# A change to a kernel

A Trainium2 kernel in raw Bass. Each change is traced through the code before it is run; then its result is given, and at the end why.

## The inputs

From the reference program:

~~~python
kernel_name = 'mk_flamingo_gated_d2_seqx_r8_3fdc34'
~~~

The reference program's inputs, by name, type and shape:

~~~text
x: float32 [4, 256, 256]
itok_BxS_13_99985: int32 [4, 256]
ctx_2048: float32 [4, 256, 256]
mask_BxSxS2_ff0: float32 [4, 256, 256]
g_xattn: float32 [2]
g_ffn: float32 [2]
L0_ffn_w_gate: float32 [1024, 256]
L0_ffn_w_up: float32 [1024, 256]
L0_ffn_w_down: float32 [256, 1024]
L1_xattn_wq: float32 [256, 256]
L1_xattn_bq: float32 [256]
L1_xattn_wk: float32 [256, 256]
L1_xattn_bk: float32 [256]
L1_xattn_wv: float32 [256, 256]
L1_xattn_bv: float32 [256]
L1_xattn_wo: float32 [256, 256]
L1_xattn_bo: float32 [256]
L1_ffn_positions: int32 [2, 128]
L1_ffn_ln1_w: float32 [256]
L1_ffn_ln2_w: float32 [256]
L1_ffn_q_w: float32 [3072, 256]
L1_ffn_kv_w: float32 [4160, 256]
L1_ffn_o_w: float32 [256, 2048]
L1_ffn_gate_w: float32 [16, 256]
L1_ffn_w1: float32 [16, 352, 256]
L1_ffn_w2: float32 [16, 256, 176]
L1_ffn_sh_gu_w: float32 [704, 256]
L1_ffn_sh_down_w: float32 [256, 352]
~~~

## The kernel

This version passes the check below. Parts that the changes do not touch are left out, as marked.

~~~python
import concourse.bass as bass
from concourse import mybir
from contextlib import ExitStack
P = 128
B, S, D = 4, 256, 256
T = B * S // P
TB = S // P
C = D // P
E0 = 4
VOCAB = 12500
F0 = 1024
FC = F0 // P
# ... lines 13 to 16 left out
E1, TOPK, I1 = 16, 4, 176
SHI = 2 * I1
ROUTED = E1 * I1 // P
CH = -(-(E1 * I1 + SHI) // P)
WCH = 4 * P + D
ROWS = CH * P
HALF = I1 // 2
EX = E1 + SHI // I1
BLOCKS = (B * S * TOPK + E1 * (P - 1)) // P
# ... lines 26 to 34 stand in the diff
XSCALE, WSCALE, QSCALE, HSCALE = 2.0 ** 6, 2.0 ** 8, 2.0 ** 6, 2.0 ** 2
ASCALE = HSCALE / (WSCALE * XSCALE) ** 2
YSCALE = 0.5 / (HSCALE * WSCALE)
def flamingo(nc, x, itok, ctxT, mask, gates, w_gate, w_up, w_down, wq, wkT, wvT, wo, bq, bk, bv, bo,
             ln1c, ln2c, qwT, kwT, vwT, owT, gate_wT, w_moe, ident_d, tri_d, sel_d, out):
    f32, bf16, fp16, i32 = mybir.dt.float32, mybir.dt.bfloat16, mybir.dt.float16, mybir.dt.int32
    ALU, ACT, AX = mybir.AluOpType, mybir.ActivationFunctionType, mybir.AxisListType
    ctx = ExitStack()
    with ctx:
        def sb(name, shape, dt=f32):
            return ctx.enter_context(nc.sbuf_tensor(name, shape, dt))
        def sem(name):
            return ctx.enter_context(nc.semaphore(name))
        xs = sb("xs", [P, T, D])
        hid = sb("hid", [P, T, D])
        arm = sb("arm", [P, 43008])
# ... lines 51 to 54 left out
        probs_at, scores_at = 30720, 34816
# ... lines 56 to 71 left out
        xT2 = armK[:, 12288:14336].bitcast(fp16).rearrange("p (k c n) -> p k c n", k=2, c=C)
        scores = arm[:, scores_at:scores_at + 8192].rearrange("p (r h s) -> p r h s", r=2, h=XH)
        vaug = arm[:, 16384:16384 + T * XH * XA].rearrange("p (t h a) -> p t h a", t=T, h=XH)
# ... lines 75 to 81 stand in the diff
        SB = (4, 7)
        xTf = front[:, 512:1024].rearrange("p (u n) -> p u n", u=TB)
        lnrow = front[:, 1024:1280]
        stg = front[:, 1280:2304].rearrange("p (r n) -> p r n", r=2)
        gu = arm[:, 14336:14336 + 4 * ROWS].bitcast(fp16).rearrange("p (l g k n) -> p l g k n", l=2, g=2, k=C)
        dn_at = probs_at - 2 * D
        dn = arm[0:HALF, dn_at:dn_at + 2 * D * EX].bitcast(fp16)
        def gu_part(l, k, at):
            return gu[:, l, :, k, bass.ds(at, I1)]
        def dn_part(l, half, at):
            return dn[:, bass.ds(at + 2 * D * l + D * half, D)]
        def dn_slot(s):
            return arm[0:HALF, dn_at + 2 * D * s:dn_at + 2 * D * s + 2 * D]
# ... lines 95 to 109 left out
        XB = 4
        xg = arm[:, 0:XB * XROW].rearrange("p (r n) -> p r n", r=XB)
        yb = arm[:, 1088:1088 + XB * D].rearrange("p (r n) -> p r n", r=XB)
        xgT = arm[:, 41984:43008].bitcast(fp16).rearrange("p (r l n) -> p r l n", r=XB, l=2)
# ... lines 114 to 126 stand in the diff
            PLACES["k", n] = PIECE * n, PIECE * (n - 1) if n else 8192
            PLACES["q", n] = 4096 + PIECE * n, 4096 + PIECE * (n - 1)
            PLACES["v", n] = probs_at + PIECE * n, probs_at + PIECE * (n - 1)
            PLACES["o", n] = 9216 + PIECE * n if n < 3 else probs_at + 3 * PIECE, 9216 + PIECE * (n - 1) if n else 7168
# ... lines 131 to 225 left out
        vv = sb("vv", [P, 2, E1])
        eq = front[:, 2304:2432].rearrange("p (u k e) -> p u k e", u=2, k=TOPK)
        rowsI = sb("rowsI", [P, T, TOPK], i32)
# ... lines 229 to 241 stand in the diff
        def halfs(i):
            return bank[i][:, :].bitcast(bf16)
        names = ("x0 x1 tok gates ctx wkv consts raw biases wqo late qw kw vw ow ow_last dn0 dn1 pad").split()
        ld = {n: sem("ld_" + n) for n in names}
        ld_mask = [sem(f"ld_mask{i}") for i in range(2)]
        ld_gu = [sem(f"ld_gu{i}") for i in range(2)]
        ld_x, st_y = [sem(f"ld_xg{i}") for i in range(XB)], [sem(f"st_y{i}") for i in range(XB)]
        ld_y, st_x = [sem(f"ld_y{i}") for i in range(5)], [sem(f"st_x{i}") for i in range(TOPK)]
        st_out = sem("st_out")
        vec_step, pow_in, pow_out = sem("vec_step"), sem("pow_in"), sem("pow_out")
        identb_ready, tg_ready, pool_made, trib_ready = (
            sem(n) for n in "identb_ready tg_ready pool_made trib_ready".split())
        vaug_zero, stage_zero, keys_zero, kproj, keys_staged, keys_T, keysT_ready, vproj, v_ready = (
            sem(n) for n in "vaug_zero stage_zero keys_zero kproj keys_staged keys_T keysT_ready vproj v_ready".split())
        wabs_ready, wsum_ready, ternary_ready, xwb_ready, xwT_psum, xwT_ready, diag_ready, swb_psum, swb_ready = (
            sem(n) for n in ("wabs_ready wsum_ready ternary_ready xwb_ready xwT_psum xwT_ready diag_ready swb_psum "
                             "swb_ready").split())
        a_h, a_hTp, a_z, a_zsel, a_th, a_gu, a_guTp, a_guTs, a_hTs, a_y, a_x1 = (
            sem("a_" + n) for n in "h hTp z zsel th gu guTp guTs hTs y x1".split())
        b_xq, b_xqTp, b_xqTs, b_gu, b_th, b_p, b_cols, b_scaled, b_q, b_qTp, b_qTs, b_d, b_x2 = (
            sem("b_" + n) for n in "xq xqTp xqTs gu th p cols scaled q qTp qTs d x2".split())
        c_xq, c_xqTp, c_xqTs, c_qp, c_qf, c_qhi, c_q, c_qTp, c_qTs, c_s, c_sm, c_nm, c_p, c_pTp, c_pTs = (
            sem("c_" + n) for n in "xq xqTp xqTs qp qf qhi q qTp qTs s sm nm p pTp pTs".split())
        c_pv, c_pvs, c_oT, c_o, c_oqTp, c_oqTs, c_op, c_biased, c_x3 = (
            sem("c_" + n) for n in "pv pvs oT o oqTp oqTs op biased x3".split())
        w_hi, w_lo, w_scaled = sem("w_hi"), sem("w_lo"), sem("w_scaled")
# ... lines 268 to 275 stand in the diff
        VO = {}
        def vo_step(i, late):
            b, h = divmod(i, NH)
# ... lines 279 to 299 left out
        HEAD = 6
        UNITS = ([("S", t, k) for t in range(HEAD) for k in range(2)] + [("R", r, 0) for r in range(BLOCKS)]
                 + [("S", t, k) for t in range(HEAD, T) for k in range(2)])
        UNIT = {u: n for n, u in enumerate(UNITS)}
        SUMS = [u[:2] for u in UNITS if u[0] == "R" or u[2] == 1]
# ... lines 305 to 347 left out
        block = ctx.enter_context(nc.Block())
        @block.sync
        def _(sp):
            sp.dma_start(xs[:, 0:2, :], x[:, 0:2, :]).then_inc(ld["x0"], 16)
            sp.dma_start(ctxT_sb[:, :, :], ctxT).then_inc(ld["ctx"], 16)
            sp.dma_start(xw[:, 0, :, :], wkT).then_inc(ld["wkv"], 16)
            sp.dma_start(xw[:, 1, :, :], wvT).then_inc(ld["wkv"], 16)
            for k, w in enumerate((w_gate, w_up, w_down)):
                sp.dma_start(wraw[:, k, :], w).then_inc(ld["raw"], 16)
            sp.dma_start(xs[:, 2:T, :], x[:, 2:T, :]).then_inc(ld["x1"], 16)
            sp.dma_start(tri[:, :], tri_d).then_inc(ld["late"], 16)
# ... lines 359 to 367 stand in the diff
                if t == T // 2 + 1:
                    sp.wait_ge(c_s, T * T // 2)
                    sp.dma_start(armK[:, 0:4096], kwT).then_inc(ld["kw"], 16)
            sp.wait_ge(c_s, T * T)
            sp.dma_start(armK[:, 4096:8192], qwT).then_inc(ld["qw"], 16)
            sp.wait_ge(c_pv, XG * T)
            sp.dma_start(arm[:, probs_at:probs_at + 4096], vwT).then_inc(ld["vw"], 16)
            sp.wait_ge(c_x3, T)
            sp.dma_start(armK[:, 9216:12288], owT[:, 0:3 * PIECE]).then_inc(ld["ow"], 16)
            for n in range(CH):
# ... lines 378 to 381 left out
                if n == 1:
                    sp.wait_ge(w_lo, SPLIT["v", PIECES - 1] + 1)
                    sp.dma_start(raw_piece("o", PIECES - 1), owT[:, 3 * PIECE:4 * PIECE]).then_inc(ld["ow_last"], 16)
            sp.wait_ge(w_lo, SPLIT["o", PIECES - 1] + 1)
            sp.wait_ge(d_vo, VO["V", B - 1, NV - 1] + 1)
            for s in range(EX):
                if s == DN_EARLY:
                    sp.wait_ge(d_a, B * NH)
                for half, lo, hi, p, c in dn_rows(s):
                    sp.dma_start(dn_slot(s + 2)[lo:hi, D * half:D * half + D],
                                 w_moe[p:p + hi - lo, WCH * c + 4 * P:WCH * c + WCH]).then_inc(
                                     ld["dn0" if s < DN_EARLY else "dn1"], 16)
            sp.wait_ge(e_made, 2)
            for r in range(BLOCKS):
                if r < TOPK:
# ... lines 397 to 404 stand in the diff
                for r in range(XB):
                    sp.wait_ge(st_y[r], 16 * len(range(r, last + 1, XB)))
                rows = ytab[TOPK * P * lo:TOPK * P * hi, :].rearrange("(t p k) n -> p t k n", p=P, k=TOPK)[:, :, k, :]
                sp.dma_start(arm[:, at:at + D * (hi - lo)].rearrange("p (t n) -> p t n", n=D),
                             rows).then_inc(ld_y[part], 16)
            for n, t in enumerate(VSUM):
                sp.wait_ge(e_out, n + 1)
                sp.dma_start(out[:, t, :], xs[:, t, :]).then_inc(st_out, 16)
            for t in PSUM:
                sp.wait_ge(e_pool_side, POOL_SIDE["sum", 3, t])
                sp.dma_start(out[:, t, :], xs[:, t, :]).then_inc(st_out, 16)
            sp.wait_ge(st_out, 16 * T)
        @block.gpsimd
        def _(pool):
            nc.gpsimd.memset(magic[:, :], MAGIC).then_inc(pool_made, 1)
            nc.gpsimd.memset(nhalf[:, :], -0.5).then_inc(pool_made, 1)
# ... lines 421 to 429 stand in the diff
            pool.wait_ge(pool_made, 7)
            nc.gpsimd.iota(eob[0:1, :], [[RANKS, E1]], base=0, channel_multiplier=0,
                           allow_small_or_imprecise_dtypes=True).then_inc(pool_made, 1)
# ... lines 433 to 439 stand in the diff
            nc.gpsimd.memset(onesb[:, :], 1.0).then_inc(pool_made, 1)
# ... lines 441 to 447 stand in the diff
                        nc.gpsimd.indirect_dma_start(
                            xtab, bass.IndirectOffsetOnAxis(ap=rowsI[:, TB * b + u, k:k + 1], axis=0), xrow[:, u, :],
                            None).then_inc(st_x[k], 16)
            def x_lo(t):
                pool.wait_ge(e_act_side, ACT_SIDE["hi", t])
                full = xTf[:, t % TB, :].rearrange("p (c n) -> p c n", c=C)
                hi, lo = (xT2[:, l, :, P * t:P * t + P] for l in range(2))
                nc.gpsimd.tensor_tensor(lo, full, hi, ALU.subtract).then_inc(e_pool_side, 1)
            def residual(b):
                for t in range(TB * b, TB * b + TB):
                    pool.wait_ge(e_act_side, ACT_SIDE["hs", t])
                    nc.gpsimd.tensor_tensor(xs[:, t, :], xs[:, t, :], hid[:, t, :], ALU.add).then_inc(e_pool_side, 1)
# ... lines 460 to 492 left out
            for u in range(TB):
                x_lo(TB * (B - 1) + u)
            residual(B - 1)
# ... lines 496 to 501 stand in the diff
                    None).then_inc(st_y[r % XB], 16)
            for t in PSUM:
                pool.wait_ge(e_ys, S_ORDER["S", t] + 1)
            for n, (part, t) in enumerate(POOL_SUMS):
                pool.wait_ge(e_act_side, ACT_SIDE["ys", part, t])
                if n >= len(PSUM):
                    pool.wait_ge(e_pool_side, POOL_SIDE["sum", *POOL_SUMS[n - len(PSUM)]])
                nc.gpsimd.tensor_tensor(xs[:, t, :], xs[:, t, :], yin(part, t), ALU.add).then_inc(e_pool_side, 1)
        @block.vector
        def _(dve):
            steps = [0]
            def run(ins):
                steps[0] += 1
                ins.then_inc(vec_step, 1)
            def settle():
                dve.wait_ge(vec_step, steps[0])
            def step(ins):
                run(ins)
                settle()
# ... lines 521 to 530 left out
            dve.wait_ge(ld["consts"], 16)
            V.tensor_copy(identb[:, :], ident[:, :]).then_inc(identb_ready, 1)
            V.tensor_copy(identh[:, :], ident[:, :]).then_inc(identb_ready, 1)
            dve.wait_ge(ld["x0"], 16)
            ln_stats(("A", 0), xs[:, 0, :], 1e-5)
            ln_stats(("A", 1), xs[:, 1, :], 1e-5)
            dve.wait_ge(ld["tok"], 16)
# ... lines 538 to 554 left out
            def keys(t):
                if t == 0:
                    dve.wait_ge(ld["biases"], 64)
# ... lines 558 to 563 left out
            def values(t):
                if t == 0:
                    dve.wait_ge(vaug_zero, 1 + XG)
                    dve.wait_ge(ld["biases"], 64)
# ... lines 568 to 577 left out
            def int8_weights():
                dve.wait_ge(ld["wqo"], 32)
# ... lines 580 to 597 left out
            def ternary(k):
                dst = (gub[:, 0, :, :], gub[:, 1, :, :], dnb[:, :, :])[k].rearrange("p c n -> p (c n)")
# ... lines 600 to 612 left out
            def zsel(t):
                dve.wait_ge(a_z, 2 * t + 2)
                step(V.tensor_scalar(zbuf, bank[0][:, 0:D], em[:, 0, t:t + 1], None, ALU.mult))
                for e in range(1, E0):
                    ins = V.scalar_tensor_tensor(zbuf, bank[e // 2][:, D * (e % 2):D * (e % 2) + D],
# ... lines 618 to 625 left out
            def x1(t):
                dve.wait_ge(a_y, t + 1)
                for e in range(E0):
                    ins = V.scalar_tensor_tensor(xs[:, t, :], bank[e // 2][:, D * (e % 2):D * (e % 2) + D],
# ... lines 630 to 699 left out
            def c_scores(t, k):
# ... lines 701 to 705 left out
                for i in range(2):
                    h = 2 * k + i
                    V.tensor_tensor_reduce(
                        out=scores[:, t % 2, h, :], in0=bank[SB[k % 2]][:, S * i:S * i + S], in1=maskt[:, t % 2, :],
                        scale=1.0, scalar=NEG, op0=ALU.add, op1=ALU.max,
                        accum_out=mxC[:, t % 2, h:h + 1]).then_inc(c_sm, 1)
# ... lines 712 to 734 left out
            def d_square(t):
                j = JOB["R", t]
                if t < TB:
                    dve.wait_ge(a_hTp, T)
# ... lines 739 to 746 stand in the diff
                                            accum_out=mv[:, j, 1:2]))
                V.tensor_scalar(powin[:, j:j + 1], mv[:, j, 1:2], 1e-6, None, ALU.add).then_inc(pow_in, 1)
            def d_scale(t):
                j = JOB["R", t]
                dve.wait_ge(pow_out, j + 1)
                V.tensor_scalar(hbuf[:, t % TB, :], hid[:, t, :], rstd[:, j:j + 1], None, ALU.mult).then_inc(d_xn, 1)
            def vo_read(key):
# ... lines 754 to 758 left out
                if kind in "TX":
                    if kind == "T":
                        if n == 0:
                            dve.wait_ge(ld["late"], 64)
                        if b >= 2:
                            dve.wait_ge(e_pool_side, POOL_SIDE["lo", TB * (b - 2) + u])
# ... lines 765 to 781 left out
                elif kind == "G":
                    both = p[:, 0:TB * E1].rearrange("p (u e) -> p u e", u=TB)
                    step(V.tensor_reduce(lg[:, :, 0, 8:9], both, AX.X, ALU.max, negate=True))
                    V.tensor_tensor(lg[:, :, 1, :], both, lg[:, :, 0, 8:9].broadcast_to([P, TB, E1]),
                                    ALU.add).then_inc(d_vofree, 1)
                elif kind == "R":
                    e_rank(b, n, p[:, 0:TB * E1].rearrange("p (u e) -> p u e", u=TB))
                elif kind == "N":
                    e_plan(n, p[:, 0:E1])
# ... lines 791 to 803 stand in the diff
                dve.wait_ge(d_vofree, n + 1)
                for u in range(TB):
                    run(V.max(m8[:, u, :], vv[:, u, :]))
                settle()
                run(V.tensor_scalar(rowsI[:, two, :], m8[:, :, 0:TOPK], 1.0, 0.0, ALU.subtract, ALU.max))
                step(V.tensor_tensor(eq[:, :, :, :], vv[:, :, None, :].broadcast_to([P, TB, TOPK, E1]),
                                     m8[:, :, 0:TOPK, None].broadcast_to([P, TB, TOPK, E1]), ALU.is_equal))
# ... lines 811 to 817 stand in the diff
                V.tensor_scalar(tiles, counts, 1.0 / P, (P - 0.5 - P / 2) / P, ALU.mult, ALU.add).then_inc(d_vofree, 1)
                dve.wait_ge(d_vofree, n + 1)
                step(V.tensor_scalar(tiles, tiles, MAGIC, None, ALU.add))
                step(V.tensor_scalar(tiles, tiles, MAGIC, 1.0, ALU.subtract, ALU.max))
                step(V.tensor_tensor(plan[:, 0:E1, :], tri16, tiles[:, None, :].broadcast_to([P, E1, E1]), ALU.mult))
                step(V.tensor_reduce(ends, plan[:, 0:E1, :], AX.X, ALU.add))
                step(V.tensor_scalar(after, ends, jcol[:, 0:1], None, ALU.is_le))
                run(V.tensor_reduce(pcol[:, 0:1], after, AX.X, ALU.add))
                step(V.tensor_tensor_reduce(out=junk[:, :], in0=after, in1=tiles, scale=1.0, scalar=0.0,
                                            op0=ALU.mult, op1=ALU.add, accum_out=pcol[:, 1:2]))
# ... lines 828 to 834 stand in the diff
                dve.wait_ge(e_made, 1)
            def split_lo(kind, n):
                hi, lo = split_out(kind, n)
# ... lines 838 to 840 left out
            for i in range(FRONT):
# ... lines 842 to 903 left out
                if i == 0:
                    dve.wait_ge(ld["x1"], 16)
# ... lines 906 to 941 left out
            def d_add(b):
                dve.wait_ge(d_op, NH * (b + 1))
                for u in range(TB):
                    ins = V.scalar_tensor_tensor(hid[:, TB * b + u, :], bank[7][:, D * u:D * u + D],
                                                 1 / (QSCALE * WSCALE), hid[:, TB * b + u, :], ALU.mult, ALU.add)
                    run(ins) if u < TB - 1 else ins.then_inc(d_added, 1)
# ... lines 948 to 955 left out
            def e_scale(t):
# ... lines 957 to 961 left out
                V.scalar_tensor_tensor(xrow[:, t % TB, 0:D], hid[:, t, :], rstd[:, j:j + 1], lnrow, ALU.mult,
                                       ALU.mult).then_inc(e_x2, 1)
            def ln_diagonals():
                V.tensor_scalar(tgy[:, :], tg[:, 3:4], YSCALE, None, ALU.mult).then_inc(trib_ready, 1)
                for c in range(C):
                    V.tensor_scalar(lnd[:, c, :], ident[:, :], ln2_sb[:, c:c + 1], None, ALU.mult).then_inc(trib_ready, 1)
            def e_route(b):
                mx8, ex, rest = lg[:, :, 0, :], lg[:, :, 1, :], lg[:, :, 2, :]
                dve.wait_ge(e_act_side, ACT_SIDE["exp", b])
# ... lines 971 to 978 left out
                V.tensor_scalar(kb[:, TB * b:TB * b + TB, :], rest, 0.0, None, ALU.is_lt).then_inc(e_w, 1)
            def e_weights(b):
# ... lines 981 to 986 left out
                dve.wait_ge(e_w, 2 * b + 1)
                if b + 1 < B:
                    step(V.tensor_tensor(kbs[:, b + 1, :], kbs[:, b, :], kb[:, TB * b, :], ALU.add))
                    V.tensor_tensor(kbs[:, b + 1, :], kbs[:, b + 1, :], kb[:, TB * b + 1, :], ALU.add).then_inc(e_w, 1)
                    dve.wait_ge(e_w, 2 * b + 2)
# ... lines 992 to 1029 left out
                    {11: e_route, 12: e_weights, 14: e_chosen}[h](b - 1)
                if b >= 1 and h == 4:
                    d_add(b - 1)
            def expert_x_lo(r):
# ... lines 1034 to 1045 stand in the diff
                dve.wait_ge(e_th, n + 1)
                step(V.scalar_tensor_tensor(g, g, 1.0, gate, ALU.add, ALU.mult))
                if n >= 2:
# ... lines 1049 to 1054 left out
            def shared_out(n):
                kind, t, k = UNITS[n]
                dve.wait_ge(e_dn, n + 1)
                dve.wait_ge(e_pool_side, POOL_SIDE["xs", t])
                V.scalar_tensor_tensor(xs[:, t, :], bank[6 + SUM[kind, t] % 2][:, 0:D], tgy[:, 0:1], xs[:, t, :], ALU.mult,
                                       ALU.add).then_inc(e_ys, 1)
            def combine(part, t):
# ... lines 1062 to 1067 left out
                ins = V.scalar_tensor_tensor(xs[:, t, :], yin(part, t), ws[:, t, k:k + 1], xs[:, t, :], ALU.mult, ALU.add)
                ins.then_inc(e_out, 1) if k == 0 else run(ins)
            for n in range(UNITS_N + 3):
# ... lines 1071 to 1074 left out
                if n == 1:
                    run(V.tensor_tensor(tri16, iota16[:, :, None].broadcast_to([P, E1, E1]),
                                        iota16[:, None, :].broadcast_to([P, E1, E1]), ALU.is_ge))
                if n in (4, 8, 9):
                    {4: e_route, 8: e_weights, 9: e_chosen}[n](B - 1)
                for key in LATE_AT.get(n, ()):
                    vo_read(key)
                if 3 <= n and UNITS[n - 3][0] == "S" and UNITS[n - 3][2] == 1:
# ... lines 1083 to 1089 stand in the diff
                    expert_a_lo(n - 1)
                if n >= UNITS_N:
                    for t in VSUM[2 * (n - UNITS_N):2 * (n - UNITS_N) + 2]:
# ... lines 1093 to 1097 left out
        @block.scalar
        def _(act):
            A = nc.scalar
            for dst, src, n in ((ident[:, :], ident_d, "consts"),
# ... lines 1102 to 1106 left out
                act.dma_start(dst, src).then_inc(ld[n], 16)
            act.wait_ge(ld["gates"], 16)
            A.activation(tg[:, :], gcol[:, :], ACT.Tanh).then_inc(tg_ready, 1)
            def copy(dst, src, s):
                A.copy(dst, src).then_inc(s, 1)
# ... lines 1112 to 1116 left out
            def a_tanh(t):
# ... lines 1118 to 1120 left out
                A.activation(ubuf, zbuf, ACT.Tanh, scale=0.5).then_inc(a_th, 1)
# ... lines 1122 to 1131 left out
            def b_tanh(t, j):
# ... lines 1133 to 1137 left out
                A.activation(thB[:, j, :], bank[0][:, :], ACT.Tanh, scale=cb[:, t, 3:4]).then_inc(b_th, 1)
# ... lines 1139 to 1143 left out
            def b_scale(t):
                act.wait_ge(b_cols, t + 1)
                A.activation(pB, pB, ACT.Identity, bias=magic[:, 0:1], scale=cb[:, t, 7:8]).then_inc(b_scaled, 1)
# ... lines 1147 to 1151 left out
            def c_query_hi(t):
# ... lines 1153 to 1159 left out
                copy(s[:, :, 0:2, :], rows[:, :, None, :].broadcast_to([P, XH, 2, XD]), c_qhi)
# ... lines 1161 to 1165 left out
            def c_exp(t, k):
                if k % 2 == 0:
                    act.wait_ge(c_nm, XG * t + k // 2 + 1)
                for h in range(2 * k, 2 * k + 2):
                    sc = scores[:, t % 2, h, :]
                    ins = A.activation(sc, sc, ACT.Exp, bias=nmC[:, t % 2, h:h + 1])
# ... lines 1172 to 1177 stand in the diff
            def c_oT_(t):
                act.wait_ge(c_pv, XG * (t + 1))
                if t >= 1:
# ... lines 1181 to 1195 left out
            def magnitudes():
                act.wait_ge(ld["raw"], 48)
                for k in range(3):
                    if k:
                        act.wait_ge(wabs_ready, k)
                    A.activation(wmag, wraw[:, k, :], ACT.Abs,
                                 accum_out=wsum[:, k:k + 1]).then_inc(wabs_ready, 1)
            def split_hi(kind, n):
                if kind in "kqv" and n == 0:
                    act.wait_ge(ld[kind + "w"], 16)
                if kind == "o":
                    act.wait_ge(ld["ow_last" if n == PIECES - 1 else "ow"], 16)
                if kind == "gu":
                    act.wait_ge(ld_gu[n % 2], 16 * (n // 2 + 1))
                if kind == "dn":
                    part = "dn0" if n < DN_EARLY else "dn1"
                    act.wait_ge(ld[part], DN_PARTS[part])
# ... lines 1213 to 1220 left out
                if kind == "dn":
                    raw = split_in(kind, n)
                    A.activation(raw, raw, ACT.Copy, scale=WSCALE).then_inc(w_scaled, 1)
                    act.wait_ge(w_scaled, n + 1)
                    copy(split_out(kind, n)[0], raw, w_hi)
                else:
                    A.activation(split_out(kind, n)[0], split_in(kind, n), ACT.Copy, scale=WSCALE).then_inc(w_hi, 1)
            a_hT(0)
            for i in range(FRONT):
# ... lines 1230 to 1285 left out
                if g and i == 1:
                    act.wait_ge(pool_made, 1)
# ... lines 1288 to 1305 left out
            def route_exp(b):
                act.wait_ge(d_vofree, VO["G", b, 0] + 1)
                A.activation(lg[:, :, 1, :], lg[:, :, 1, :], ACT.Exp, scale=1 / XSCALE).then_inc(e_act_side, 1)
            def x_hi(b):
# ... lines 1310 to 1313 left out
                for t in range(TB * b, TB * b + TB):
                    act.wait_ge(e_x2, t + 1)
                    A.activation(hid[:, t, :], hid[:, t, :], ACT.Copy, scale=tg[:, 3:4]).then_inc(e_act_side, 1)
            G = B * NH
            act.wait_ge(ternary_ready, 3)
            for i in range(STEPS):
                b, h = divmod(i, NH)
                if 4 <= i < G + 4:
# ... lines 1322 to 1325 left out
                    A.activation(attnT[:, g % 2, 0, :], bank[5][:, 0:S], ACT.Copy, scale=QSCALE).then_inc(d_ah, 1)
# ... lines 1327 to 1330 left out
                if i < G:
# ... lines 1332 to 1334 left out
                    A.activation(qk[:, i % 2, 0, :], bank[i % 2][:, :], ACT.Copy,
                                 scale=QSCALE / (XSCALE * WSCALE)).then_inc(d_qh, 1)
# ... lines 1337 to 1345 left out
                if 1 <= i < G + 1:
# ... lines 1347 to 1351 left out
                    A.activation(probD[:, r, 0:P], bank[2 + r][:, 0:P], ACT.Exp, bias=nmD[:, r, 0:1],
                                 scale=SCALE / QSCALE ** 2, accum_out=rsD[:, r, 0:1]).then_inc(d_e, 1)
                    A.activation(probD[:, r, P:3 * P], bank[2 + r][:, P:3 * P], ACT.Exp, bias=nmD[:, r, 1:2],
                                 scale=SCALE / QSCALE ** 2, accum_out=rsD[:, r, 1:2]).then_inc(d_e, 1)
                if i in SPLIT_AT:
                    split_hi(*SPLIT_AT[i])
            def expert_x_hi(r):
                act.wait_ge(e_xt, r + 1)
                if r >= XB:
                    act.wait_ge(e_gu, UNIT["R", r - XB, 0] + 1)
                A.activation(xgT[:, r % XB, 0, :], bank[3 + r % 2][:, 0:D], ACT.Copy,
                             scale=XSCALE).then_inc(e_xh, 1)
            def expert_tanh(n):
# ... lines 1365 to 1367 left out
                A.activation(thE[:, n % 2, :], bank[n % 3][:, 0:I1], ACT.Tanh,
                             scale=0.5 / (WSCALE * XSCALE)).then_inc(e_th, 1)
# ... lines 1370 to 1374 left out
            def expert_out(n):
                r = UNITS[n][1]
                act.wait_ge(e_dn, n + 1)
                if r >= XB:
                    act.wait_ge(st_y[r % XB], 16 * (r // XB))
                A.activation(yb[:, r % XB, :], bank[6 + SUM["R", r] % 2][:, 0:D], ACT.Copy,
                             scale=YSCALE).then_inc(e_yr, 1)
# ... lines 1382 to 1398 left out
            for part, t in POOL_SUMS:
                act.wait_ge(ld_y[part], 16)
                k = YIN[part][0]
                A.activation(yin(part, t), yin(part, t), ACT.Copy, scale=ws[:, t, k:k + 1]).then_inc(e_act_side, 1)
        @block.tensor
        def _(pe):
            M = nc.tensor.matmul
            Tr = nc.tensor.transpose
            def key_value(item):
                n = list(KV.values()).index(item)
                if n == 0:
                    pe.wait_ge(ld["wkv"], 32)
# ... lines 1411 to 1557 left out
            def vo_make(key):
# ... lines 1559 to 1568 left out
                if kind in "TX":
# ... lines 1570 to 1573 left out
                    pe.wait_ge(d_xn if kind == "T" else e_x2, t + 1)
# ... lines 1575 to 1580 left out
                elif kind == "G":
                    pe.wait_ge(d_vofree, VO["X", b, TB - 1] + 1)
                    pe.wait_ge(ld["late"], 64)
# ... lines 1584 to 1587 left out
                elif kind == "R":
                    pe.wait_ge(e_w, 2 * b + 1)
# ... lines 1590 to 1600 left out
                elif kind == "Q":
                    pe.wait_ge(e_made, 1)
# ... lines 1603 to 1633 left out
            pe.wait_ge(ld["ctx"], 16)
            a_zz(0)
            for i in range(FRONT):
# ... lines 1637 to 1660 left out
                if i == 0:
                    pe.wait_ge(wabs_ready, 3)
                    pe.wait_ge(pool_made, 3)
# ... lines 1664 to 1774 left out
            def expert_x(r):
                pe.wait_ge(ld_x[r % XB], 16 * (r // XB + 1))
# ... lines 1777 to 1784 left out
            def expert_index(r):
                why = "the plan clamps the expert of a block to 0..E1-1"
                _, (e,) = nc.values_load_multi_w_load_instructions(
                    ejI[0:1, r:r + 1], engines=(nc.tensor.engine,), min_val=0, max_val=E1 - 1,
                    skip_runtime_bounds_check_because=why)
# ... lines 1790 to 1823 left out
            def expert_down(n, e):
# ... lines 1825 to 1827 left out
                if k == 0 and group >= 2:
                    before, of = SUMS[group - 2]
# ... lines 1830 to 1864 left out
def kernel(**inputs):
# ... lines 1866 to 1880 left out
    expert = np.arange(ROUTED * P) // I1
# ... lines 1882 to 1885 left out
    pad = np.zeros((CH * P - E1 * I1 - SHI, D), np.float32)
    up = np.concatenate([w1[:, I1:, :].reshape(-1, D), sgu[SHI:], pad])
# ... lines 1888 to 1932 left out
~~~

## The check

Each version is built for the chip and then run in the instruction-level simulator with its race detector on. The run must end, and the outputs must be finite and agree with the reference within bounds. A version can fail by a data race, a semaphore race, a deadlock, NaN or inf, wrong values, a read of memory that it has not written, or a refusal by the build. The simulator fills memory that was never written with NaN and refuses most reads of bytes that still belong to an earlier tile.

## Change 1, to the kernel above

~~~diff
--- before.py
+++ after.py
@@ -26,9 +26,8 @@
 RANKS = B * S
 XROW = D + E1
 YROWS = B * S * TOPK
-BIG = 1 << 14
-PADS = 3
-PAD = (E1 * RANKS + P) // P // PADS
+PADS = 4
+TAIL = 2 * E1
 MAGIC = 12582912.0
 NEG = -3.0e38
 SCALE = float(QHD) ** -0.5
@@ -75,7 +74,7 @@
         probT = arm[:, probs_at:probs_at + 4096].rearrange("p (h l n) -> p h l n", h=XH, l=TB)
         wraw = arm[:, scores_at:scores_at + 6144].rearrange("p (k n) -> p k n", k=3)
         wmag = arm[:, scores_at + 6144:scores_at + 8192]
-        xw = arm[:, probs_at + 2048:probs_at + 4096].rearrange("p (k c n) -> p k c n", k=4, c=C)
+        xw = arm[:, probs_at + 3072:probs_at + 4096].rearrange("p (k c n) -> p k c n", k=2, c=C)
         vals = arm[:, scores_at:scores_at + 8192].rearrange("p (r l n) -> p r l n", r=2, l=TB)
         attnT = front[:, 0:512].bitcast(fp16).rearrange("p (r k n) -> p r k n", r=2, k=2)
         xrow = armW[:, 2560:2560 + TB * XROW].rearrange("p (u n) -> p u n", u=TB)
@@ -114,13 +113,13 @@
         thE = arm[:, 2624:2976].rearrange("p (r n) -> p r n", r=2)
         actE = arm[:, 2976:3328].rearrange("p (r n) -> p r n", r=2)
         aT = arm[0:HALF, 3328:3840].bitcast(fp16).rearrange("p (r l n) -> p r l n", r=2, l=2)
-        hot = arm[:, 6912:7680].rearrange("p (j e) -> p j e", e=E1)
         tri16 = arm[:, 7680:7936].rearrange("p (a b) -> p a b", a=E1)
         plan = arm[:, 7936:8208].rearrange("p (a b) -> p a b", b=E1)
         dplan = arm[:, 8208:8304].rearrange("p (a b) -> p a b", a=2)
         vvp = arm[:, 8304:8336].rearrange("p (a b) -> p a b", a=2)
         lnd = xTf[:, 0, :].rearrange("p (c n) -> p c n", c=C)
         PIECE = 4 * D
+        PAD_LOADS = E1 + TAIL // PADS
         PIECES = 4096 // PIECE
         PLACES = {}
         for n in range(PIECES):
@@ -229,13 +228,13 @@
         ws = sb("ws", [P, T, TOPK])
         iota16, eob, tok4, jcol = sb("iota16", [P, E1]), sb("eob", [P, E1], bf16), sb("tok4", [P, T]), sb("jcol", [P, 1])
         eqk, krow = front[:, 2432:2560].rearrange("p (u k e) -> p u k e", u=2, k=TOPK), sb("krow", [P, 2, E1])
-        tables = [arm[:, 11776 + 48 * k:11776 + 48 * k + 48] for k in range(5)]
-        ejf, dstf, ejI, rbI, dstI = tables[0], tables[1], *(w.bitcast(i32) for w in tables[2:])
-        pcol, spare, tgy = sb("pcol", [P, 8]), sb("spare", [P, XB]), sb("tgy", [P, 1])
+        tables = [arm[:, 11776 + 48 * k:11776 + 48 * k + 48] for k in range(3)]
+        ejI, rbI, dstI = (w.bitcast(i32) for w in tables[:3])
+        pcol, tgy = sb("pcol", [P, 8]), sb("tgy", [P, 1])
         junk = sb("junk", [P, E1])
-        padrow = hid[:, 6:8, :].rearrange("p a n -> p (a n)")[:, 0:XROW]
-        xtab = nc.dram_tensor("xtab", (E1 * RANKS + P, XROW), f32, kind="Internal").ap()
-        ytab = nc.dram_tensor("ytab", (YROWS + XB * P, D), f32, kind="Internal").ap()
+        padrow = arm[:, probs_at:probs_at + 2 * PADS * XROW].rearrange("p (m n) -> p m n", m=2 * PADS)
+        xtab = nc.dram_tensor("xtab", (E1 * RANKS + TAIL * P, XROW), f32, kind="Internal").ap()
+        ytab = nc.dram_tensor("ytab", (YROWS + 2 * PADS * P, D), f32, kind="Internal").ap()
         wqo = hid[:, 0:4, :].rearrange("p (k c) n -> p k c n", k=2)
         diag = hid[:, 4:6, :].rearrange("p a (i n) -> p (a i) n", i=2)
         bank = [ctx.enter_context(nc.psum_tensor(f"bank{i}", [P, 512], f32)) for i in range(8)]
@@ -268,8 +267,8 @@
         d_xn, d_vo, d_vofree, d_xT2, d_qkp, d_qh, d_qs, d_s, d_nm, d_e, d_p, d_pTp, d_pTs = (
             sem("d_" + n) for n in "xn vo vofree xT2 qkp qh qs s nm e p pTp pTs".split())
         d_a, d_ah, d_as, d_op, d_added = (sem("d_" + n) for n in "a ah as op added".split())
-        e_x2, e_w, e_row, e_made, e_act_side, e_pool_side, e_xt, e_xh, e_xl, e_out = (
-            sem("e_" + n) for n in "x2 w row made act_side pool_side xt xh xl out".split())
+        e_x2, e_w, e_row, e_made, e_dst, e_act_side, e_pool_side, e_xt, e_xh, e_xl, e_out = (
+            sem("e_" + n) for n in "x2 w row made dst act_side pool_side xt xh xl out".split())
         e_gu, e_th, e_act, e_at, e_ah, e_al, e_dn, e_yr, e_ys = (
             sem("e_" + n) for n in "gu th act at ah al dn yr ys".split())
         NV = TB * (NH * HD // 512)
@@ -359,9 +358,12 @@
             for i in range(2):
                 sp.dma_start(maskt[:, i, :], mask[i]).then_inc(ld_mask[i], 16)
             sp.wait_ge(pool_made, 5)
-            for n in range(PADS):
-                sp.dma_start(xtab[P * PAD * n:P * PAD * n + P * PAD, :].rearrange("(a p) n -> p a n", p=P),
-                             padrow[:, None, :].broadcast_to([P, PAD, XROW])).then_inc(ld["pad"], 16)
+            for e in range(E1):
+                sp.dma_start(xtab[RANKS * e:RANKS * e + RANKS, :].rearrange("(a p) n -> p a n", p=P),
+                             padrow[:, e % PADS, None, :].broadcast_to([P, RANKS // P, XROW])).then_inc(ld["pad"], 16)
+            for n in range(E1 * RANKS, E1 * RANKS + TAIL * P, PADS * P):
+                sp.dma_start(xtab[n:n + PADS * P, :].rearrange("(a p) n -> p a n", p=P),
+                             padrow[:, PADS:2 * PADS, :]).then_inc(ld["pad"], 16)
             for t in range(2, T):
                 sp.wait_ge(c_sm, XH * (t - 1))
                 sp.dma_start(maskt[:, t % 2, :], mask[t]).then_inc(ld_mask[t % 2], 16)
@@ -397,8 +399,8 @@
                     sp.wait_ge(st_x[TOPK - 1 - r], 16 * T)
                 if r >= XB:
                     sp.wait_ge(e_xt, r - XB + 1)
-                    sp.wait_ge(e_xl, r - XB + 2)
-                at = sp.value_load(rbI[0:1, r:r + 1], min_val=0, max_val=E1 * RANKS)
+                    sp.wait_ge(e_dst, r - XB + 1)
+                at = sp.value_load(rbI[0:1, r:r + 1], min_val=0, max_val=E1 * RANKS + TAIL * P - P)
                 sp.dma_start(xg[:, r % XB, :], xtab[bass.ds(at, P), :]).then_inc(ld_x[r % XB], 16)
             for part, (k, lo, hi, at) in enumerate(YIN):
                 last = BLOCKS - 1 - k
@@ -421,9 +423,9 @@
             nc.gpsimd.memset(ones[:, :], 1.0).then_inc(pool_made, 1)
             pool.wait_ge(pool_made, 3)
             nc.gpsimd.memset(armK[:, 9216:10240], 0.0).then_inc(stage_zero, 1)
-            nc.gpsimd.memset(padrow, 0.0).then_inc(pool_made, 1)
-            nc.gpsimd.iota(spare[:, :], [[P, XB]], base=YROWS - BIG, channel_multiplier=1,
-                           allow_small_or_imprecise_dtypes=True).then_inc(pool_made, 1)
+            nc.gpsimd.memset(padrow[:, :, :], 0.0).then_inc(pool_made, 1)
+            pool.wait_ge(pool_made, 4)
+            nc.gpsimd.iota(padrow[:, :, D:XROW].bitcast(i32), [[P, 2 * PADS], [0, E1]], base=YROWS, channel_multiplier=1).then_inc(pool_made, 1)
             nc.gpsimd.iota(iota16[:, :], [[1, E1]], base=0, channel_multiplier=0,
                            allow_small_or_imprecise_dtypes=True).then_inc(pool_made, 1)
             nc.gpsimd.memset(eob[:, :], 0.0).then_inc(pool_made, 1)
@@ -433,7 +435,7 @@
             pool.wait_ge(pool_made, 8)
             nc.gpsimd.memset(eob[32:33, :], 1.0).then_inc(pool_made, 1)
             pool.wait_ge(pool_made, 9)
-            nc.gpsimd.iota(tok4[:, :], [[TOPK * P, T]], base=-BIG, channel_multiplier=TOPK,
+            nc.gpsimd.iota(tok4[:, :], [[TOPK * P, T]], base=0, channel_multiplier=TOPK,
                            allow_small_or_imprecise_dtypes=True).then_inc(pool_made, 1)
             nc.gpsimd.iota(jcol[:, :], [[0, 1]], base=0, channel_multiplier=1,
                            allow_small_or_imprecise_dtypes=True).then_inc(pool_made, 1)
@@ -441,7 +443,7 @@
             nc.gpsimd.memset(kbs[:, 0, :], 0.0).then_inc(pool_made, 1)
             def scatter_rows(b):
                 if b == 0:
-                    pool.wait_ge(ld["pad"], 16 * PADS)
+                    pool.wait_ge(ld["pad"], 16 * PAD_LOADS)
                 pool.wait_ge(e_row, b + 1)
                 for k in range(TOPK)[::-1]:
                     for u in range(TB):
@@ -496,6 +498,16 @@
             for r in range(BLOCKS):
                 if DN_FIRST + r < EX:
                     dn_lo(DN_FIRST + r)
+                if r == 0:
+                    pool.wait_ge(e_made, 2)
+                why = "the plan clamps the expert of a block to 0..E1-1"
+                _, (e,) = nc.values_load_multi_w_load_instructions(
+                    ejI[0:1, r:r + 1], engines=(nc.gpsimd.engine,), min_val=0, max_val=E1 - 1,
+                    skip_runtime_bounds_check_because=why)
+                pool.wait_ge(ld_x[r % XB], 16 * (r // XB + 1))
+                nc.gpsimd.tensor_copy(dstI[:, r:r + 1],
+                                      xg[:, r % XB, D:XROW].bitcast(i32)[:, bass.ds(e, 1)]).then_inc(e_dst, 1)
+                pool.wait_ge(e_dst, r + 1)
                 pool.wait_ge(e_yr, r + 1)
                 nc.gpsimd.indirect_dma_start(
                     ytab, bass.IndirectOffsetOnAxis(ap=dstI[:, r:r + 1], axis=0), yb[:, r % XB, :],
@@ -739,8 +751,6 @@
                     dve.wait_ge(b_xqTp, T)
                 else:
                     dve.wait_ge(d_vo, VO["T", t // TB - 1, t % TB] + 1)
-                if t == T - TB:
-                    dve.wait_ge(ld["pad"], 16 * PADS)
                 step(ln_norm(("D", t), xs[:, t, :], hid[:, t, :]))
                 step(V.tensor_tensor_reduce(out=hbuf[:, t % TB, :], in0=hid[:, t, :], in1=hid[:, t, :],
                                             scale=1.0 / D, scalar=0.0, op0=ALU.mult, op1=ALU.add,
@@ -791,13 +801,10 @@
                 else:
                     both = p[:, 0:96].rearrange("p (a j) -> p a j", a=2)
                     run(V.tensor_scalar(rbI[:, :], both[:, 0, :], float(P), None, ALU.mult))
-                    run(V.tensor_copy(ejf[:, :], both[:, 1, :]))
                     V.tensor_copy(ejI[:, :], both[:, 1, :]).then_inc(d_vofree, 1)
                     settle()
                     dve.wait_ge(d_vofree, n + 1)
                     V.tensor_copy(junk[:, 0:1], pcol[:, 3:4]).then_inc(e_made, 1)
-                    step(V.tensor_tensor(hot[:, :, :], iota16[:, None, :].broadcast_to([P, 48, E1]),
-                                         ejf[:, :, None].broadcast_to([P, 48, E1]), ALU.is_equal))
             def e_rank(b, n, ranks):
                 two = slice(TB * b, TB * b + TB)
                 V.tensor_tensor(vv[:, :, :], ranks, kb[:, two, :], ALU.mult).then_inc(d_vofree, 1)
@@ -811,7 +818,7 @@
                 step(V.tensor_tensor(eqk[:, :, :, :], eq[:, :, :, :],
                                      iota16[:, None, 0:TOPK, None].broadcast_to([P, TB, TOPK, E1]), ALU.mult))
                 step(V.tensor_reduce(krow[:, :, :], eqk.rearrange("p u k e -> p u e k"), AX.X, ALU.add))
-                V.tensor_tensor(xrow[:, :, D:XROW], krow[:, :, :], tok4[:, two, None].broadcast_to([P, TB, E1]),
+                V.tensor_tensor(xrow[:, :, D:XROW].bitcast(i32), krow[:, :, :], tok4[:, two, None].broadcast_to([P, TB, E1]),
                                 ALU.add).then_inc(e_row, 1)
             def e_plan(n, counts):
                 tiles, ends, after = plan[:, E1, :], vvp[:, 0, :], vvp[:, 1, :]
@@ -828,7 +835,8 @@
                 step(V.scalar_tensor_tensor(pcol[:, 2:3], pcol[:, 0:1], float(RANKS // P), pcol[:, 1:2], ALU.mult,
                                             ALU.subtract))
                 run(V.tensor_scalar(pcol[:, 4:5], pcol[:, 0:1], float(E1 - 1), None, ALU.min))
-                step(V.tensor_scalar(pcol[:, 3:4], pcol[:, 2:3], jcol[:, 0:1], float(E1 * RANKS // P), ALU.add, ALU.min))
+                step(V.tensor_scalar(pcol[:, 3:4], pcol[:, 2:3], jcol[:, 0:1], float(E1 * RANKS // P + TAIL - 1), ALU.add,
+                                     ALU.min))
                 run(V.tensor_scalar(dplan[:, 0, :], ident[:, 0:48], pcol[:, 3:4], None, ALU.mult))
                 V.tensor_scalar(dplan[:, 1, :], ident[:, 0:48], pcol[:, 4:5], None, ALU.mult).then_inc(e_made, 1)
                 settle()
@@ -1034,12 +1042,6 @@
                 dve.wait_ge(e_xh, r + 1)
                 V.scalar_tensor_tensor(xgT[:, r % XB, 1, :], bank[3 + r % 2][:, 0:D], XSCALE,
                                        xgT[:, r % XB, 0, :], ALU.mult, ALU.subtract).then_inc(e_xl, 1)
-            def expert_rows(r):
-                dve.wait_ge(ld_x[r % XB], 16 * (r // XB + 1))
-                step(V.tensor_tensor_reduce(out=junk[:, :], in0=xg[:, r % XB, D:XROW], in1=hot[:, r, :], scale=1.0,
-                                            scalar=0.0, op0=ALU.mult, op1=ALU.add, accum_out=dstf[:, r:r + 1]))
-                run(V.tensor_scalar(dstI[:, r:r + 1], dstf[:, r:r + 1], spare[:, r % XB:r % XB + 1], float(BIG), ALU.min,
-                                    ALU.add))
             def expert_act(n):
                 g = thE[:, n % 2, :]
                 gate, up = bank[n % 3][:, 0:I1], bank[n % 3][:, I1:2 * I1]
@@ -1083,7 +1085,6 @@
                     shared_out(n - 3)
                 if n + 2 < UNITS_N and UNITS[n + 2][0] == "R":
                     expert_x_lo(UNITS[n + 2][1])
-                    expert_rows(UNITS[n + 2][1])
                 if n < UNITS_N:
                     expert_act(n)
                 if 1 <= n <= UNITS_N:
@@ -1172,6 +1173,8 @@
                 ins.then_inc(c_p, 1)
             def c_pT(t, n):
                 act.wait_ge(c_pTp, T * t + n + 1)
+                if t == 0 and n == 0:
+                    act.wait_ge(ld["pad"], 16 * PAD_LOADS)
                 if t >= 1:
                     act.wait_ge(c_pv, XG * (t - 1) + n // 2 + 1)
                 copy(probT[:, 2 * n:2 * n + 2, :, :], bank[5][:, :], c_pTs)
~~~

### Trace

1. The diff, in order.
 - Constants: BIG and PAD go; PADS=4, TAIL=32.
 - `xw` moves to arm 33792..34816 with k=2.
 - `hot` goes; `PAD_LOADS` comes.
 - `tables` has three entries; ejf, dstf and spare go.
 - `padrow` moves from hid to arm; xtab and ytab are resized.
 - New semaphore `e_dst`.
 - SP's pad stores change. Block loads wait on e_dst in place of e_xl, with a larger row bound.
 - Pool: padrow memset and int32 iota; tok4 base 0; pad wait. The block loop loads a register and copies dstI.
 - DVE: the pad wait before hid is removed; ejf, hot and `expert_rows` are removed; the row tail is written as int32; the clamp is raised.
 - ACT: `c_pT` waits on pad.

2. Sizes. T=8, XROW=272, RANKS=1024, YROWS=4096. BLOCKS = (4096+2032)//128 = 47. Pad loads: 16 for experts plus range(16384, 20480, 512) = 8, so 24. PAD_LOADS = 16+32//4 = 24, which agrees with `16 * PAD_LOADS` = 384. Expert stores cover rows 0..16383 and tail stores cover 16384..20479; xtab has 16384+4096 = 20480 rows. All covered.

3. Does the moved padrow overlap live bytes? It takes 30720 to 30720+8*272 = 32896. `xw` now starts at 33792, inside its former range 32768..34816. Its inner size is 1024/(2*2) = 256, as before (2048/(4*2)), and the printed loads use only k=0 and 1. The next printed user is probT, 30720..34816, written by `c_pT`. Its first call waits on `ld["pad"]` at 384, and later calls follow on ACT. The `vw` load follows c_pv, later still. Views on lines 56-71 are left out, so an earlier tenant of 30720..32768 cannot be tested.

4. Is padrow complete before the stores? Pool counts: magic 1, nhalf 2, ones 3, memset padrow 4, `pool.wait_ge(pool_made, 4)`, iota padrow 5. SP waits for 5. The wait at 4 orders the iota after the memset, a needed step because the Trainium skill's GPSIMD page says consecutive Pool instructions do not act as a barrier between cores. iota16 makes 6 and eob 7, so the later waits 7, 8, 9 keep their counts. The increments have one engine as source and the values were used likewise before.

5. Pad values: iota pattern [[128,8],[0,16]], base 4096, channel 1 gives 4096+128m+p, at most 4096+896+127 = 5119. ytab has 4096+1024 = 5120 rows. In range. The bits are held in f32 memory as tiny finite numbers, moved only by DMA and the int32 copy on the printed lines; the PE's read lines are left out.

6. Real values. `krow + tok4` is computed in fp32 and written through an i32 view: 4*(128t+p)+k, at most 4095, exact. A token's column e holds its k where expert e was chosen; other columns are never selected, since the row sits only in chosen experts' ranges. Both iota and clamp give i32 row numbers that the scatter takes directly. The former subtraction of BIG and `min` with spare are no longer needed.

7. Clamp. Past the last expert, pcol0=16, pcol1=total, so pcol3 = 128-total+j. Total is at least 32, so block 46 gives at most 142. Other partitions are clamped at 128+31 = 159; 159*128 = 20352 = the value_load bound 16384+4096-128. The load of 128 rows ends at 20480. Expert is min(16,15) = 15, and every padrow column holds the same number.

8. Can two blocks' scatters write the same spare row unordered? Expert pads use 128*(e%4)+p. Only an expert's last block is partly pad, and `tiles` is at least 1, so experts e and e+4 place their padded blocks at r and r' >= r+4. `expert_out(r+4)` waits `st_y[r % XB]` at 16*((r+4)//4), so scatter r has landed; ACT's order carries that to r', and Pool waits e_yr r'+1. Tail blocks 128+j use m=4+(j%4), again repeating every four blocks. Expert slots are 0..3 and tail slots 4..7, so the two groups never meet. The collision closes by that wait.

9. New Pool lines. `pool.wait_ge(e_made, 2)`: count 1 comes from dplan, count 2 from junk, issued after settle and the d_vofree wait, so ejI and rbI are written. The ld_x wait, 16*(r//4+1), precedes the copy. Copy columns 256+e lie in 256..271. Pool reads and writes SBUF only, legal. `e_dst` at r+1 precedes the indirect DMA reading dstI, which closes the cross-core read. The register load mirrors PE's `expert_index`, which also runs once per block.

10. xg reuse. Load r>=4 waits e_xt r-3 (PE done with r-4) and e_dst r-3 (Pool's copy of r-4 done). `expert_rows` was DVE's printed xg reader; it is gone, so dropping e_xl releases nothing. Those same waits follow Pool's and PE's ld_x waits, so a second increment of ld_x cannot meet the earlier wait. The DVE wait removed with `expert_rows` protected only its own read.

11. Does e_dst create a cycle? Load r needs Pool's copy r-4, which follows Pool's iteration r-5 and thus e_yr r-4, that is expert_out(r-5). Trips: load 4 needs only copy 0; load 5 needs expert_out(0); load 46 needs expert_out(41). In DVE's loop, x_lo of unit n+2 shares iteration n with `shared_out(n - 3)`, which comes first; unit r-5 is n-3 when r is n+2. So output n-3 must precede x n+2 on ACT too, and PE must issue down r-5 before x r. ACT lines 1382-1398 and PE's loop are left out. DVE needs only a_lo(r-5), issued two iterations earlier. Pool's `dn_lo` now also stands before load r, with its ACT half on unseen lines. The printed order shows no cycle, though the margin is one place.

12. Removed pad wait in `d_square`: it guarded hid[6:8] as the pad source. padrow is in arm now, so it has nothing left to guard. scatter_rows still waits 384 before writing xtab, and st_x carries that to SP's loads.

13. Tables at 11776..11920 lie inside the former 11776..12016. junk stays defined and in use; hot, ejf, dstf, spare and BIG have no printed remaining use.

14. Forecast: no certain fault is found. The riskiest accesses are the shared spare rows, closed by expert_out's `st_y` wait, and the e_dst dependency, which the DVE order suggests is satisfied. What remains is the unseen ACT and PE loop order, with deadlock as the second choice.

Verdict before the run: it passes the check (chance of passing: 77 in 100).

### Result

The version passed the check. It also gave the right result on a Trainium2 chip.

## Why change 1 passed

A near version failed with a data race:

~~~text
RaceCondition: Single-core race (core 0)
WRITE(ytab) without proper synchronization with prior op WRITE(ytab) that updates st_y2 to 16, but this WRITE only waited on st_y2 >= 0. Both are SDMA packets (numbered per (queue, engine) ring, over the whole run, in the order their producers registered them): prior is packet #34 on SWDGE queue 0 (qPoolDynamic) engine 4; current is packet #37 on SWDGE queue 0 (qPoolDynamic) engine 4: same ring (engine 4), but no packet from #34 up to (not including) #37 carries DMB or WB, and a bit on the later packet itself orders nothing before it. Remedy: DMB or WB on the earlier packet (or one between the [cut]
[cut]
~~~

From that version to this one (the hunks that bear on the fault; 5 others are left out):

~~~diff
--- before.py
+++ after.py
@@ -27,6 +27,6 @@
 XROW = D + E1
 YROWS = B * S * TOPK
-PADS = 3
-PAD = (E1 * RANKS + P) // P // PADS
+PADS = 4
+TAIL = 2 * E1
 MAGIC = 12582912.0
 NEG = -3.0e38
@@ -232,7 +233,7 @@
         pcol, tgy = sb("pcol", [P, 8]), sb("tgy", [P, 1])
         junk = sb("junk", [P, E1])
-        padrow = hid[:, 6:8, :].rearrange("p a n -> p (a n)")[:, 0:XROW]
-        xtab = nc.dram_tensor("xtab", (E1 * RANKS + P, XROW), f32, kind="Internal").ap()
-        ytab = nc.dram_tensor("ytab", (YROWS + XB * P, D), f32, kind="Internal").ap()
+        padrow = arm[:, probs_at:probs_at + 2 * PADS * XROW].rearrange("p (m n) -> p m n", m=2 * PADS)
+        xtab = nc.dram_tensor("xtab", (E1 * RANKS + TAIL * P, XROW), f32, kind="Internal").ap()
+        ytab = nc.dram_tensor("ytab", (YROWS + 2 * PADS * P, D), f32, kind="Internal").ap()
         wqo = hid[:, 0:4, :].rearrange("p (k c) n -> p k c n", k=2)
         diag = hid[:, 4:6, :].rearrange("p a (i n) -> p (a i) n", i=2)
@@ -358,7 +359,10 @@
                 sp.dma_start(maskt[:, i, :], mask[i]).then_inc(ld_mask[i], 16)
             sp.wait_ge(pool_made, 5)
-            for n in range(PADS):
-                sp.dma_start(xtab[P * PAD * n:P * PAD * n + P * PAD, :].rearrange("(a p) n -> p a n", p=P),
-                             padrow[:, None, :].broadcast_to([P, PAD, XROW])).then_inc(ld["pad"], 16)
+            for e in range(E1):
+                sp.dma_start(xtab[RANKS * e:RANKS * e + RANKS, :].rearrange("(a p) n -> p a n", p=P),
+                             padrow[:, e % PADS, None, :].broadcast_to([P, RANKS // P, XROW])).then_inc(ld["pad"], 16)
+            for n in range(E1 * RANKS, E1 * RANKS + TAIL * P, PADS * P):
+                sp.dma_start(xtab[n:n + PADS * P, :].rearrange("(a p) n -> p a n", p=P),
+                             padrow[:, PADS:2 * PADS, :]).then_inc(ld["pad"], 16)
             for t in range(2, T):
                 sp.wait_ge(c_sm, XH * (t - 1))
@@ -397,5 +401,5 @@
                     sp.wait_ge(e_xt, r - XB + 1)
                     sp.wait_ge(e_dst, r - XB + 1)
-                at = sp.value_load(rbI[0:1, r:r + 1], min_val=0, max_val=E1 * RANKS)
+                at = sp.value_load(rbI[0:1, r:r + 1], min_val=0, max_val=E1 * RANKS + TAIL * P - P)
                 sp.dma_start(xg[:, r % XB, :], xtab[bass.ds(at, P), :]).then_inc(ld_x[r % XB], 16)
             for part, (k, lo, hi, at) in enumerate(YIN):
@@ -420,7 +424,7 @@
             pool.wait_ge(pool_made, 3)
             nc.gpsimd.memset(armK[:, 9216:10240], 0.0).then_inc(stage_zero, 1)
-            nc.gpsimd.memset(padrow, 0.0).then_inc(pool_made, 1)
+            nc.gpsimd.memset(padrow[:, :, :], 0.0).then_inc(pool_made, 1)
             pool.wait_ge(pool_made, 4)
-            nc.gpsimd.iota(padrow[:, D:XROW].bitcast(i32), [[0, E1]], base=YROWS, channel_multiplier=1).then_inc(pool_made, 1)
+            nc.gpsimd.iota(padrow[:, :, D:XROW].bitcast(i32), [[P, 2 * PADS], [0, E1]], base=YROWS, channel_multiplier=1).then_inc(pool_made, 1)
             nc.gpsimd.iota(iota16[:, :], [[1, E1]], base=0, channel_multiplier=0,
                            allow_small_or_imprecise_dtypes=True).then_inc(pool_made, 1)
@@ -834,5 +836,6 @@
                                             ALU.subtract))
                 run(V.tensor_scalar(pcol[:, 4:5], pcol[:, 0:1], float(E1 - 1), None, ALU.min))
-                step(V.tensor_scalar(pcol[:, 3:4], pcol[:, 2:3], jcol[:, 0:1], float(E1 * RANKS // P), ALU.add, ALU.min))
+                step(V.tensor_scalar(pcol[:, 3:4], pcol[:, 2:3], jcol[:, 0:1], float(E1 * RANKS // P + TAIL - 1), ALU.add,
+                                     ALU.min))
                 run(V.tensor_scalar(dplan[:, 0, :], ident[:, 0:48], pcol[:, 3:4], None, ALU.mult))
                 V.tensor_scalar(dplan[:, 1, :], ident[:, 0:48], pcol[:, 4:5], None, ALU.mult).then_inc(e_made, 1)
~~~

The easiest place to break is the spare part of `ytab`. In this kernel pad entries must scatter somewhere, and two scatters may share rows only if the earlier one has landed. This decides the case, and it comes from the checker's message and the code.

In the near version every pad row held `YROWS` plus the partition. Blocks with pads therefore wrote into the same 128 rows. The message shows a scatter that raises `st_y2` to 16, which is block 2's, the first to raise `st_y[2]`, followed by another write that had waited only for `st_y2 >= 0`. A shared ring did not order them.

In the passing kernel before the change, `spare[:, r % XB:r % XB + 1]` gave each of four block residues its own rows. The new version puts the slot into the data: `padrow[:, e % PADS, None, :]` gives experts slots 0 to 3, and `padrow[:, PADS:2 * PADS, :]` gives tail blocks slots 4 to 7. The clamp, raised by `TAIL - 1`, keeps tail blocks apart.

Because `tiles` is at least 1, equal slots lie at least four blocks apart. There `act.wait_ge(st_y[r % XB], 16 * (r // XB))` has seen the earlier scatter complete, and `e_yr` carries that order to Pool's next scatter.

The trace in hindsight. The forecast was right, and step 8 decided it by counting slots and following `st_y` through `e_yr`. Step 6 is false in "Both iota and clamp give i32 row numbers that the scatter takes directly": the scatter takes iota numbers for pads and the `krow` plus `tok4` sum for tokens, while the clamped `pcol` column becomes `rbI`, the load row. Step 4 misapplies its page in "a needed step because": the hazard stated there is a different core's partitions, but memset and iota both cover `padrow` from partition 0. The recounted 24 loads, 5119, 20352 and 142 hold. Step 3 left earlier tenants of the region unseen, and step 11 rested on left-out ACT and PE loops; the pass settles both for the simulator's run.

To carry over. When the spare destination of padded scatter rows moves from a per-block table into the data, count how many blocks apart equal rows can recur and find the completion wait that spans that distance.
